# A change to a kernel

A Trainium2 kernel in Tile. Each change is traced through the code before it is run; then its result is given, and at the end why.

## The inputs

From the reference program:

~~~python
kernel_name = 'mk_rec_standalone_d1_rec_9f20fc'
def setup_inputs(seed: int = 0):
    np.random.seed(seed)
    _w = jnp.asarray
    def _rec_inputs():
        import jax
        import jax.numpy as jnp
        _rk = jax.random.key(seed)
        r_sparse_embedding = -9.29491e-06 + 0.100016 * jax.random.normal(jax.random.fold_in(_rk, 1), (1024, 39, 64), jnp.float32)
        return r_sparse_embedding
    r_sparse_embedding = _rec_inputs()
    def _L0_rec_setup():
        import jax, jax.numpy as jnp
        import numpy as np
        B, F, E = (2048, 39, 64)
        HID = [64, 64, 64]
        def _cin_layer(Xk, X0, W, b):
            O = W.shape[0]
            Hk, Fdim = (Xk.shape[1], X0.shape[1])
            Wr = W.reshape(O, Hk, Fdim)
            return jnp.einsum('bhe,bfe,ohf->boe', Xk, X0, Wr) + b[None, :, None]
        key = jax.random.key(seed)
        ks = jax.random.split(key, 10)
        x = jax.random.normal(ks[0], (B, F, E), dtype=jnp.float32) * 0.1
        in0, in12 = (F * F, F * HID[0])
        W0 = jax.random.normal(ks[1], (HID[0], in0), dtype=jnp.float32) * 0.02
        b0 = jnp.zeros((HID[0],), dtype=jnp.float32)
        W1 = jax.random.normal(ks[2], (HID[1], in12), dtype=jnp.float32) * 0.02
        b1 = jnp.zeros((HID[1],), dtype=jnp.float32)
        W2 = jax.random.normal(ks[3], (HID[2], in12), dtype=jnp.float32) * 0.02
        b2 = jnp.zeros((HID[2],), dtype=jnp.float32)
        fc_w = jax.random.normal(ks[4], (1, sum(HID)), dtype=jnp.float32) * 0.05
        fc_b = jnp.zeros((1,), dtype=jnp.float32)
        return {'sparse_embedding': x, 'W0': W0, 'b0': b0, 'W1': W1, 'b1': b1, 'W2': W2, 'b2': b2, 'fc_w': fc_w, 'fc_b': fc_b}
    _L0_rec_all = _L0_rec_setup()
    _L0_rec_in = {k: v for k, v in _L0_rec_all.items() if k in ('W0', 'b0', 'W1', 'b1', 'W2', 'b2', 'fc_w', 'fc_b', )}
    del _L0_rec_all
    return {
        "r_sparse_embedding": r_sparse_embedding,
        "L0_rec_W0": _L0_rec_in["W0"],
        "L0_rec_b0": _L0_rec_in["b0"],
        "L0_rec_W1": _L0_rec_in["W1"],
        "L0_rec_b1": _L0_rec_in["b1"],
        "L0_rec_W2": _L0_rec_in["W2"],
        "L0_rec_b2": _L0_rec_in["b2"],
        "L0_rec_fc_w": _L0_rec_in["fc_w"],
        "L0_rec_fc_b": _L0_rec_in["fc_b"],
    }
~~~

## The kernel

This version passes the check below.

~~~python
from contextlib import ExitStack
import concourse.bass as bass
import concourse.tile as tile
from concourse import mybir
from concourse._compat import with_exitstack
F32 = mybir.dt.float32
I32 = mybir.dt.int32
AF = mybir.ActivationFunctionType
ALU = mybir.AluOpType
AX = mybir.AxisListType
B, F, E, H = 1024, 39, 64, 64
FH = F * H
NG = 3
K = NG * F
STEP = (0, 15, 9, 6)
BASE = (0, 3, 5, 20)
LAST = 11
EXTRA = (None, 6, 17, 28)
NX = 11
HR = 64
PAIRS = ((0, 1), (0, 2), (0, 3), (1, 2), (2, 3), (1, 3))
NPAIR = len(PAIRS)
ORDER = (0, 1, 3, 2, 4, 5)
NCHUNK = NPAIR + 1
MM = 512
SUB = 1024
BLK = 2048
NA = 10
NQ = NA // 2
NW = 20
BB = BLK // E
SB = SUB // E
NBLK = B // BB
FT = F + 1
NTAB = 3
_dist = sorted(
    min(d % F, -d % F)
    for i, k in PAIRS
    for j in range(NG)
    for d in [(STEP[k] - STEP[i]) * j + BASE[k] - BASE[i]]
)
assert sorted(_dist + [LAST]) == list(range(1, F // 2 + 1))
assert max(2 * s + b for s, b in zip(STEP, BASE)) < F
assert K + NX == 128 and EXTRA[1:] == tuple(6 + LAST * i for i in range(3))
@with_exitstack
def cin_kernel(ctx: ExitStack, tc: tile.TileContext, x, w0t, b0, w1, b1, w2, b2, fc_w, fc_b, out):
    nc = tc.nc
    PSUM = bass.MemoryType.PSUM
    DRAM = bass.MemoryType.DRAM
    const = ctx.enter_context(tc.tile_pool(name="const", bufs=1))
    dram = ctx.enter_context(tc.tile_pool(name="dram", bufs=1, space=DRAM))
    prods = ctx.enter_context(tc.tile_pool(name="prods", bufs=4))
    psum = ctx.enter_context(tc.tile_pool(name="psum", bufs=8, space=PSUM))
    ctx.enter_context(tc.manual_schedule())
    xv = x.rearrange("b f e -> f b e")
    xd = [dram.tile([2 * FT, BLK], F32, name=f"xd{k}") for k in range(NTAB)]
    xh = [dram.tile([FT, SUB], F32, name=f"xh{k}") for k in range(2)]
    def bank(name):
        return psum.tile([128, MM], F32, name=name, tag="po")
    def load(n, engine=nc.sync):
        first = n % 2 * FT
        engine.dma_start(
            xd[n // 2 % NTAB][first : first + F].rearrange("f (b e) -> f b e", e=E),
            xv[:, n * BB : (n + 1) * BB, :],
        )
    def gather_rows(dst, table, k):
        nc.gpsimd.indirect_dma_start(
            dst, None, table, bass.IndirectOffsetOnAxis(ap=lists[:, k : k + 1], axis=0)
        )
    def roll(n):
        for i in range(4):
            k = n % 2 * 4 + i
            gather_rows(rt[n % 2][:, i], xd[n // 2 % NTAB][: FT if k < 4 else 2 * FT], k)
    def roll_half(n):
        for k, dst in enumerate((ut, vt)):
            gather_rows(dst[n // 2 % 2], xd[n // 2 % NTAB], 8 + k)
    wa = const.tile([128, NCHUNK, 2 * H], F32, name="wa")
    fc = const.tile([H, 2], F32, name="fc")
    v2 = const.tile([128, 2, H], F32, name="v2")
    bias = const.tile([H, 2], F32, name="bias")
    b0s = const.tile([H, 1], F32, name="b0s")
    fc0s = const.tile([128, 1], F32, name="fc0s")
    fcb = const.tile([1, 1], F32, name="fcb")
    wfin = const.tile([H + F, 1], F32, name="wfin")
    kfin = const.tile([1, 1], F32, name="kfin")
    lists = const.tile([128, 10], I32, name="lists")
    rt = [const.tile([128, 4, BLK], F32, name=f"r{k}") for k in range(2)]
    ut = [const.tile([128, BLK], F32, name=f"u{k}") for k in range(2)]
    vt = [const.tile([128, BLK], F32, name=f"v{k}") for k in range(2)]
    both = const.tile([128, F * FT], F32, name="both")
    pairs = const.tile([128, NCHUNK, 128], F32, name="pairs")
    unit = const.tile([128, 128], F32, name="unit")
    def product(n, c, cols=slice(0, BLK), p=None):
        if p is None:
            p = prods.tile([128, BLK], F32, name="p", tag="p")
        if c < NPAIR:
            i, k = PAIRS[c]
            r = rt[n % 2]
            nc.vector.tensor_tensor(p[:, cols], r[:, i, cols], r[:, k, cols], ALU.mult)
        else:
            nc.vector.tensor_tensor(p, ut[n // 2 % 2], vt[n // 2 % 2], ALU.mult)
        return p
    prep = tc.tile_pool(name="prep", bufs=1)
    with prep as prep:
        w2s = prep.tile([128, FH // 2], F32, name="w2s")
        w1s = prep.tile([128, FH // 2], F32, name="w1s")
        w0s = prep.tile([128, NW * H], F32, name="w0s")
        part = prep.tile([FT, 4 * NA, H], F32, name="part")
        fcrow = prep.tile([128, 3 * H], F32, name="fcrow")
        column = prep.tile([128, 2, 32], F32, name="column")
        fc2 = prep.tile([128, H], F32, name="fc2")
        ones = prep.tile([16, 2, 128], F32, name="ones")
        warm = prep.tile([1, 1], F32, name="warm")
        place = prep.tile([128, 1], I32, name="place")
        apart = prep.tile([128, 128], I32, name="apart")
        shifts = prep.tile([128, 3, 3], F32, name="shifts")
        parity = prep.tile([128, 1], I32, name="parity")
        mask = prep.tile([128, 2], F32, name="mask")
        nc.vector.memset(fcrow, 0.0)
        nc.vector.memset(ones, 1.0)
        nc.vector.memset(fc2, 0.0)
        nc.vector.memset(v2, 0.0)
        nc.vector.memset(warm, 0.0)
        w0v = w0t.rearrange("b a h -> b (a h)")
        layers = fc_w.rearrange("o (k h) -> h (o k)", h=H)
        nc.sync.dma_start(fcrow[0::32], fc_w.to_broadcast([4, 3 * H]))
        nc.scalar.dma_start(w2s, w2.rearrange("o (s n) -> (o s) n", s=2))
        def load_half(k):
            nc.scalar.dma_start(
                xh[k][0:F].rearrange("f (b e) -> b f e", e=E), x[k * SB : (k + 1) * SB]
            )
        load_half(0)
        for s, n in enumerate((NW, F - NW)):
            nc.scalar.dma_start(
                w0s[H * s : H * s + F, 0 : n * H], w0v[:, s * NW * H : (s * NW + n) * H]
            )
        for s in range(2):
            nc.scalar.dma_start(
                w1s[H * s : H * s + H], w1[:, s * FH // 2 : (s + 1) * FH // 2]
            )
        load_half(1)
        nc.gpsimd.iota(place, pattern=[[0, 1]], base=0, channel_multiplier=1)
        for i in range(3):
            for k, by in enumerate((STEP[i + 1], BASE[i + 1], EXTRA[i + 1] - K)):
                nc.gpsimd.memset(shifts[:, k, i : i + 1], float(by))
        for k in range(2):
            nc.gpsimd.dma_start(xh[k][F:FT].rearrange("r (p c) -> p r c", c=128), ones[0:8, 0:1])
        nc.gpsimd.iota(apart, pattern=[[1, 128]], base=0, channel_multiplier=-1)
        nc.scalar.copy(warm, warm)
        pv = [bank("pv") for _ in range(2)]
        pt = [bank("pt") for _ in range(2)] + pv
        idle = bank("idle")
        pw = [bank("pw") for _ in range(2)]
        def spin(n=1, cols=MM // 2):
            for _ in range(n):
                nc.tensor.matmul(
                    idle[:, 0:cols],
                    nc.const_aps.tensor(1.0, (128, 128), F32),
                    nc.const_aps.tensor(1.0, (128, cols), F32),
                    start=True,
                    stop=True,
                )
        spin(4)
        spin(1, MM // 4)
        tmp = prep.tile([128, 16], F32, name="tmp")
        wide = prep.tile([128, 5, 3], F32, name="wide")
        fields_of = prep.tile([128, 6], F32, name="fields_of")
        third = prep.tile([128, 1], I32, name="third")
        used = [0]
        def new():
            used[0] += 1
            return tmp[:, used[0] - 1 : used[0]]
        def step(x, at, by, out=None):
            out = new() if out is None else out
            nc.vector.tensor_scalar(out, x, at, by, ALU.is_ge, ALU.mult)
            return out
        def fused(out, x, scalar, y, op0, op1):
            nc.vector.scalar_tensor_tensor(out, x, scalar, y, op0, op1)
        row, f0, j, extra, t, half, q = new(), new(), new(), new(), new(), new(), new()
        field = [fields_of[:, i : i + 1] for i in range(6)]
        nc.vector.tensor_scalar(third, place, 171, None, ALU.mult)
        nc.vector.tensor_copy(row, place)
        nc.vector.tensor_scalar(parity, place, 1, None, ALU.bitwise_and)
        nc.vector.tensor_scalar(third, third, 9, None, ALU.logical_shift_right)
        for s in range(2):
            nc.vector.tensor_scalar(mask[:, s : s + 1], parity, s, None, ALU.is_equal)
        step(row, K, 1.0, extra)
        nc.vector.tensor_copy(f0, third)
        nc.vector.tensor_scalar(wide[:, 3], shifts[:, 2], row, None, ALU.add)
        fused(j, f0, -float(NG), row, ALU.mult, ALU.add)
        nc.vector.tensor_scalar(wide[:, 0], shifts[:, 1], f0, None, ALU.add)
        nc.vector.tensor_scalar(field[0], f0, float(F), None, ALU.min)
        for quad in range(4):
            rows = slice(32 * quad, 32 * quad + 32)
            at = 2 * H + 16 * quad
            nc.vector.transpose(
                column[rows, 0], fcrow[rows, at : at + 16].unsqueeze(2).to_broadcast([32, 16, 2])
            )
        nc.vector.tensor_scalar(fc2[:, 0::32], mask, column[:, 0, 0:1], None, ALU.mult)
        for quad in range(4):
            rows = slice(32 * quad, 32 * quad + 32)
            at = H + quad % 2 * 32
            nc.vector.transpose(column[rows, 1], fcrow[rows, at : at + 32])
        fused(wide[:, 1], shifts[:, 0], j, wide[:, 0], ALU.mult, ALU.add)
        step(wide[:, 1], F, -float(F), wide[:, 2])
        nc.vector.tensor_tensor(wide[:, 1], wide[:, 1], wide[:, 2], ALU.add)
        nc.vector.tensor_tensor(wide[:, 4], wide[:, 3], wide[:, 1], ALU.subtract)
        fused(fields_of[:, 1:4], wide[:, 4], extra, wide[:, 1], ALU.mult, ALU.add)
        nc.vector.tensor_copy(lists[:, 0:4], fields_of[:, 0:4])
        nc.vector.tensor_scalar(lists[:, 4:8], fields_of[:, 0:4], float(FT), None, ALU.add)
        nc.gpsimd.memset(pairs, 0.0)
        bothv = both.rearrange("p (a b) -> p a b", b=FT)
        nc.gpsimd.memset(bothv[0:H, :, F], 0.0)
        def load_ones(k):
            nc.gpsimd.dma_start(xd[k][F::FT].rearrange("r (p c) -> p r c", c=128), ones)
        load_ones(0)
        nc.vector.tensor_scalar(unit, apart, 0, None, ALU.is_equal)
        halves = [slice(0, SUB), slice(SUB, BLK)]
        for k, cols in enumerate(halves):
            for i in range(3):
                gather_rows(rt[0][:, i, cols], xh[k], i)
            if not k:
                load(1, nc.gpsimd)
        for k, cols in enumerate(halves):
            nc.sync.dma_start(xd[0][0:F, cols], xh[k][0:F])
        gather_rows(rt[0][:, 3], xd[0][:FT], 3)
        blocks = prep.tile([128, 2, 320], F32, name="blocks")
        w2v = w2s.rearrange("p (h f) -> p h f", f=F)
        for k in range(2):
            for u in range(4):
                f0 = u // 2 * 19 + k * 10
                nc.tensor.matmul(
                    pv[k][32 * u : 32 * u + 32, 0:320],
                    fc2[:, u % 2 * 32 : u % 2 * 32 + 32],
                    w2v[:, :, f0 : f0 + 10],
                    start=True,
                    stop=True,
                )
        for s in range(2):
            for k in range(NW // 2):
                n = min(128, (F - NW * s) * H - k * 128)
                nc.tensor.transpose(
                    pw[s][0:n, k * FT : k * FT + F],
                    w0s[H * s : H * s + F, k * 128 : k * 128 + n],
                    unit[H * s : H * s + F, H * s : H * s + F],
                )
        for k in range(2):
            nc.vector.transpose(
                blocks[:, k].rearrange("p (f h) -> p f h", h=32),
                pv[k][:, 0:320].rearrange("p (h f) -> p f h", f=10),
            )
        v2c = blocks.rearrange("h k (f j) -> h (k f) j", j=32)[:, :, 0]
        for s in range(2):
            rows = slice(H * s, H * s + H)
            nc.scalar.copy(v2[rows, s, F:FT], column[rows, 1, 0:1])
        for s in range(2):
            rows = slice(H * s, H * s + H)
            nc.vector.tensor_copy(v2[rows, s, 0:20], v2c[0:H])
            nc.scalar.copy(v2[rows, s, 20:F], v2c[H:128, 1:20])
        step(row, HR, 1.0, half)
        fused(q, half, -float(HR), row, ALU.mult, ALU.add)
        nc.vector.tensor_tensor(field[4], q, step(q, F, -float(F)), ALU.add)
        nc.vector.tensor_tensor(field[4], field[4], step(q, 56, 11.0), ALU.add)
        nc.vector.tensor_scalar(field[5], q, float(F), None, ALU.min)
        fused(t, q, -50.0, step(q, 45, 1.0), ALU.add, ALU.mult)
        for y in (t, step(q, 50, -float(F)), step(q, 56, -6.0)):
            nc.vector.tensor_tensor(field[5], field[5], y, ALU.add)
        nc.vector.tensor_scalar(half, half, float(FT), None, ALU.mult)
        nc.vector.tensor_scalar(lists[:, 8:10], fields_of[:, 4:6], half, None, ALU.add)
        roll_half(0)
        roll(1)
        nc.sync.dma_start(fc0s[H:128], layers[:, 0:1])
        nc.sync.dma_start(b0s, b0.rearrange("(h o) -> h o", o=1))
        for k, t in enumerate((b1, b2)):
            nc.sync.dma_start(bias[:, k : k + 1], t.rearrange("(h o) -> h o", o=1))
            nc.sync.dma_start(fc[:, k : k + 1], layers[:, k + 1 : k + 2])
        nc.sync.dma_start(fcb, fc_b.rearrange("(p o) -> p o", o=1))
        for k in (1, 2):
            load_ones(k)
        load(2, nc.gpsimd)
        load(3, nc.gpsimd)
        copies = (nc.vector.tensor_copy, nc.scalar.copy)
        for k, (a, n) in enumerate(((0, NW), (NW, F - NW))):
            for t in range(2):
                m = (n + 1 - t) // 2
                src = pw[k][H * t : H * t + H, 0 : m * FT].rearrange("h (a b) -> h a b", b=FT)
                copies[k](bothv[0:H, a + t : a + t + 2 * m - 1 : 2, 0:F], src[:, :, 0:F])
        spin()
        w1v = w1s.rearrange("o (h f) -> o h f", f=F)
        groups = [(k, min(NA * k, F - NA)) for k in range(4)]
        for k, a in groups:
            nc.tensor.matmul(
                pt[k][:, 0 : 32 * NA],
                v2.rearrange("o s b -> o (s b)"),
                w1v[:, :, a : a + NA],
                start=True,
                stop=True,
            )
        spin()
        for k, a in groups:
            slots = part[:, NA * k : NA * k + NA].rearrange("b (j t) h -> b t j h", t=2)
            for s in range(2):
                copies[k % 2](
                    slots[:, :, :, 32 * s : 32 * s + 32],
                    pt[k][H * s : H * s + FT, 0 : 32 * NA].rearrange(
                        "b (h t j) -> b t j h", t=2, h=32
                    ),
                )
        turns = pw + pt[0:2]
        for k, a in groups:
            for j in range(NQ):
                nc.tensor.transpose(
                    turns[k][:, j * FT : j * FT + FT],
                    part[:, NA * k + 2 * j : NA * k + 2 * j + 2].rearrange("b a h -> b (a h)"),
                    unit[0:FT, 0:FT],
                )
        for k, a in groups:
            for t in range(2):
                lo = max(NA * k, a + NQ * t)
                n = a + NQ * t + NQ - lo
                copies[k % 2](
                    both[H:128, lo * FT : (lo + n) * FT],
                    turns[k][H * t : H * t + H, (NQ - n) * FT : NQ * FT],
                )
        spin(2)
        first = [prods.tile([128, BLK], F32, name="p", tag="p") for _ in range(3)]
    def weight_rows(c):
        def put(at, by, n, a, b, sa, sb, twice=True):
            out = pairs[:, c, at : at + by * (n - 1) + 1 : by]
            def diagonal(p, q, sp, sq):
                at, by = p * FT + q, sp * FT + sq
                return both[:, at : at + by * (n - 1) + 1 : by]
            if twice:
                nc.vector.tensor_tensor(
                    out, diagonal(a, b, sa, sb), diagonal(b, a, sb, sa), ALU.add
                )
            else:
                nc.scalar.copy(out, diagonal(a, b, sa, sb))
        if c == NPAIR:
            put(0, 1, F, 0, 0, 1, 1, False)
            put(39, 1, 6, 0, F, 1, 0, False)
            put(45, 1, 5, 6, 34, 1, 1)
            put(50, 1, 6, 11, 0, 1, 1)
            put(56, 1, 6, 28, 0, 1, 1)
            nc.vector.tensor_copy(pairs[:, c, HR:], pairs[:, c, 0:HR])
            return
        i, k = PAIRS[c]
        if i == 0:
            put(K, 1, NX, EXTRA[k], F, 1, 0, False)
        elif k - i == 1:
            put(K, 1, NX, EXTRA[i], EXTRA[k], 1, 1)
        for j in range(NG):
            a, b = STEP[i] * j + BASE[i], STEP[k] * j + BASE[k]
            cuts = sorted({0, F - a, F - b, F})
            for lo, hi in zip(cuts, cuts[1:]):
                put(NG * lo + j, NG, hi - lo, (a + lo) % F, (b + lo) % F, 1, 1)
    turned = []
    def weight_turn(c):
        place = len(turned) % 4 * 128
        if not place:
            tr = bank("tr")
        else:
            tr = turned[-1]
        turned.append(tr)
        at = slice(place, place + 128)
        nc.tensor.transpose(tr[:, at], pairs[:, c], unit)
        nc.scalar.copy(wa[:, c], tr[:, at])
    work = ctx.enter_context(tc.tile_pool(name="work", bufs=2))
    sums = const.tile([H + F, B], F32, name="sums")
    po, g = {}, {}
    def multiply(n, c, p, quarters=range(BLK // MM)):
        half = c == NPAIR
        for k in (n, n + 1) if half else (n,):
            if k not in po:
                po[k] = [bank("po") for _ in range(BLK // MM)]
        for m in quarters:
            for h in range(2 if half else 1):
                w = slice(h * HR, (h + 1) * HR) if half else slice(0, 128)
                nc.tensor.matmul(
                    po[n + h][m],
                    wa[w, c, :],
                    p[w, bass.ts(m, MM)],
                    start=c == opens[n + h],
                    stop=c == closes[n + h],
                )
    def fields(n):
        g[n] = []
        h = n % 2 * HR
        for m in range(BLK // SUB):
            gt = work.tile([H + F, SUB], F32, name="g", tag="g")
            nc.scalar.copy(gt[H : H + F], ut[n // 2 % 2][h : h + F, bass.ts(m, SUB)])
            g[n].append(gt)
    def finish(n):
        z = [work.tile([H, SUB], F32, name="z", tag="z") for _ in range(BLK // SUB)]
        for m in range(BLK // MM):
            nc.scalar.activation(
                z[m // 2][:, bass.ts(m % 2, MM)], po[n][m][H:128], AF.Identity, bias=fc0s[H:128]
            )
        for m in range(BLK // MM):
            at = bass.ts(m % 2, MM)
            gt = g[n][m // 2]
            nc.vector.scalar_tensor_tensor(
                gt[0:H, at], po[n][m][0:H], b0s, z[m // 2][:, at], ALU.add, ALU.mult
            )
            if m % 2:
                b_at = n * BB + m // 2 * SB
                nc.vector.tensor_reduce(
                    sums[:, b_at : b_at + SB], gt.rearrange("p (b e) -> p b e", e=E), AX.X, ALU.add
                )
    def finish_quarter(n, m):
        t = work.tile([H, MM], F32, name="zq", tag="zq")
        at = bass.ts(m % 2, MM)
        gt = g[n][m // 2][:, at]
        nc.scalar.activation(t, po[n][m][H:128], AF.Identity, bias=fc0s[H:128])
        nc.vector.scalar_tensor_tensor(gt[0:H], po[n][m][0:H], b0s, t, ALU.add, ALU.mult)
        b_at = n * BB + m * MM // E
        nc.vector.tensor_reduce(
            sums[:, b_at : b_at + MM // E], gt.rearrange("p (b e) -> p b e", e=E), AX.X, ALU.add
        )
    def last_weights(pk):
        nc.tensor.matmul(pk[0:F, 0:1], v2[0:H, 0, 0:F], bias[:, 0:1], start=True, stop=True)
        nc.tensor.matmul(pk[0:1, 1:2], bias[:, 0:1], fc[:, 0:1], start=True, stop=False)
        nc.tensor.matmul(pk[0:1, 1:2], bias[:, 1:2], fc[:, 1:2], start=False, stop=True)
        nc.vector.memset(wfin[0:H], 1.0)
        nc.scalar.copy(wfin[H : H + F], pk[0:F, 0:1])
        nc.scalar.activation(kfin, pk[0:1, 1:2], AF.Identity, bias=fcb, scale=float(E))
    AHEAD = 4
    TAIL = 2
    steps = []
    for n in range(0, NBLK, 2):
        steps += [(n, c) for c in ORDER + (NPAIR,)] + [(n + 1, c) for c in ORDER]
    opens, closes, over = {}, {}, {}
    for at, (n, c) in enumerate(steps):
        for k in (n, n + 1) if c == NPAIR else (n,):
            opens.setdefault(k, c)
            closes[k] = c
            over[k] = at
    over = {at: k for k, at in over.items()}
    p = {}
    for k, (n, c) in enumerate(steps[:3]):
        p[n, c] = first[k]
        if k != 1:
            weight_rows(c)
        if not k:
            weight_turn(c)
            spin()
        if k < 2:
            for m in range(2):
                product(n, c, slice(m * MM, (m + 1) * MM), p[n, c])
                if not k and not m:
                    weight_rows(steps[1][1])
        else:
            product(n, c, halves[0], p[n, c])
    for n, c in steps[:3]:
        product(n, c, halves[1], p[n, c])
    n, c = steps[3]
    weight_rows(c)
    p[n, c] = product(n, c)
    for k, (n, c) in enumerate(steps[:3]):
        multiply(n, c, p[n, c], (0,))
        if k < 2:
            weight_turn(steps[k + 1][1])
        multiply(n, c, p[n, c], (1,))
    for at, (n, c) in enumerate(steps[:-TAIL]):
        if c == 0 and 2 <= n and n + 4 < NBLK:
            load(n + 4)
        quarters = range(BLK // MM)
        if at < 3:
            quarters = quarters[2:]
        if at < NPAIR and at > 1:
            multiply(n, c, p[n, c], quarters[:1])
            weight_turn(steps[at + 1][1])
            quarters = quarters[1:]
        multiply(n, c, p.pop((n, c)), quarters)
        if at == NPAIR - 1:
            fields(0)
        if at == NCHUNK + 2:
            last_weights(bank("pk"))
        if at - 1 in over:
            finish(over[at - 1])
            fields(over[at - 1] + 1)
        if at + AHEAD < len(steps):
            n, c = steps[at + AHEAD]
            if at + AHEAD <= NPAIR:
                weight_rows(c)
            p[n, c] = product(n, c)
            if c == ORDER[-1] and n + 2 < NBLK:
                roll(n + 2)
                if n % 2 == 0:
                    roll_half(n + 2)
                if n < 2:
                    load(n + 4, nc.gpsimd)
    for m in range(BLK // MM):
        for n, c in steps[-TAIL:]:
            multiply(n, c, p[n, c], (m,))
        finish_quarter(NBLK - 1, m)
    y = const.tile([1, B], F32, name="y")
    outv = out.rearrange("b o -> o b")
    done = B - MM // E
    for lo, hi in ((0, MM), (MM, done), (done, B)):
        py = bank("py")[0:1, 0 : hi - lo]
        nc.tensor.matmul(py, wfin, sums[:, lo:hi], start=True, stop=True)
        if hi < B:
            nc.scalar.activation(y[:, lo:hi], py, AF.Identity, bias=kfin)
        else:
            nc.vector.tensor_scalar(y[:, lo:hi], py, kfin, None, ALU.add)
    nc.scalar.dma_start(outv[:, 0:done], y[:, 0:done])
    nc.sync.dma_start(outv[:, done:B], y[:, done:B])
def kernel(
    r_sparse_embedding,
    L0_rec_W0,
    L0_rec_b0,
    L0_rec_W1,
    L0_rec_b1,
    L0_rec_W2,
    L0_rec_b2,
    L0_rec_fc_w,
    L0_rec_fc_b,
):
    import numpy as np
    import concourse.bacc as bacc
    from concourse.bass_utils import run_bass_kernel_spmd
    ins = {
        "x": r_sparse_embedding,
        "w0t": np.asarray(L0_rec_W0).reshape(H, F, F).transpose(2, 1, 0),
        "b0": L0_rec_b0,
        "w1": L0_rec_W1,
        "b1": L0_rec_b1,
        "w2": L0_rec_W2,
        "b2": L0_rec_b2,
        "fc_w": L0_rec_fc_w,
        "fc_b": L0_rec_fc_b,
    }
    nc = bacc.Bacc("TRN2", target_bir_lowering=False, num_devices=1)
    arrays, args = {}, []
    for name, a in ins.items():
        a = np.ascontiguousarray(a)
        arrays[f"in_{name}"] = a
        args.append(
            nc.dram_tensor(f"in_{name}", a.shape, mybir.dt.from_np(a.dtype), kind="ExternalInput").ap()
        )
    args.append(nc.dram_tensor("out_y", (B, 1), F32, kind="ExternalOutput").ap())
    with tile.TileContext(nc) as tc:
        cin_kernel(tc, *args)
    r = run_bass_kernel_spmd(nc, [arrays], core_ids=[0])
    return r.results[0]["out_y"]
~~~

## The check

Each version is built for the chip and then run in the instruction-level simulator with its race detector on. The run must end, and the outputs must be finite and agree with the reference within bounds. A version can fail by a data race, a semaphore race, a deadlock, NaN or inf, wrong values, a read of memory that it has not written, or a refusal by the build. The simulator fills memory that was never written with NaN and refuses most reads of bytes that still belong to an earlier tile. Tile gives a tile its slot at its first write; tiles of one tag take their slots in the order in which the code first writes them, while other ready work may be reordered; a deadlock over slots is found when the kernel is built.

## Change 1, to the kernel above

~~~diff
--- before.py
+++ after.py
@@ -116,7 +116,6 @@
         shifts = prep.tile([128, 3, 3], F32, name="shifts")
         parity = prep.tile([128, 1], I32, name="parity")
         mask = prep.tile([128, 2], F32, name="mask")
-        nc.vector.memset(fcrow, 0.0)
         nc.vector.memset(ones, 1.0)
         nc.vector.memset(fc2, 0.0)
         nc.vector.memset(v2, 0.0)
~~~

### Trace

1. The diff has one hunk. It deletes `nc.vector.memset(fcrow, 0.0)` from the head of the prep block. It touches `fcrow`, a [128, 3*H] = [128, 192] F32 SBUF tile in pool `prep` (bufs=1, its own tag). No PSUM bank, shape, index or other tag changes. The semaphore waits Tile generated around that memset go with it.

2. Remaining writers of `fcrow`. The only one left is `nc.sync.dma_start(fcrow[0::32], fc_w.to_broadcast([4, 3 * H]))`. The slice 0::32 of 128 partitions is rows 0, 32, 64 and 96, each with 192 floats. Rows 1–31, 33–63, 65–95 and 97–127, 124 in all, have no writer. The memset was the only instruction that covered them.

3. Slot and ordering. The DMA is now the first write of `fcrow`, so the slot is given there. Could the DMA now race? Before, it had a write-after-write dependency on the memset; with the memset gone that edge has nothing to order. The transposes read what the DMA wrote, and Tile tracks that read-after-write. No race and no slot cycle follow. The neighbours on VectorE, `memset(ones, 1.0)` and the following memsets, do not touch `fcrow`.

4. First group of readers: `nc.vector.transpose(column[rows, 0], fcrow[rows, at : at + 16].unsqueeze(2).to_broadcast([32, 16, 2]))`, with `rows = slice(32 * quad, 32 * quad + 32)` and `at = 2 * H + 16 * quad`.
   - quad 0: rows 0–31, columns 128–143. Row 0 is written; rows 1–31 are not.
   - quad 1: rows 32–63, columns 144–159. Only row 32 is written.
   - quad 3: rows 96–127, columns 176–191. Only row 96 is written.
   
   Each 32×32 input block therefore has 31 unwritten rows out of 32.

5. Second group: `nc.vector.transpose(column[rows, 1], fcrow[rows, at : at + 32])` with `at = H + quad % 2 * 32`. quad 0 reads columns 64–95 of rows 0–31, quad 1 columns 96–127 of rows 32–63, and quad 3 columns 96–127 of rows 96–127. Again 31 of 32 rows were never written.

6. Do those bytes reach the output? A 32×32 transpose puts input row 0 of the quadrant into output column 0. The consumers are `column[:, 0, 0:1]` in the product with `mask`, and `column[rows, 1, 0:1]` in the copies into `v2[rows, s, F:FT]`. Both take column 0 only, which comes from rows 0, 32, 64 and 96. Columns 1–31 of `column` would hold NaN but have no reader. So `fc2`, `v2` and the final output would keep their correct finite values; wrong values do not follow.

7. Does the lack of a consumer clear the reads? The transpose operand itself spans 32 partitions; the Trainium skill's VectorE page describes its transpose as working on 32×32 blocks, so the whole block is an input. The check names a read of memory the version has not written as a failure in its own right, and unwritten bytes are filled with NaN. The suspicion is followed to a failure at the first transpose, quad 0. Reordering cannot help, since no instruction ever writes those rows.

8. Could the bytes belong to an earlier tile instead? `prep` is opened after the long-lived pools and `fcrow` has one allocation, so nothing shown places an earlier tile there. The bytes are plainly unwritten either way.

9. Other places that might have leaned on the memset. `fc2`, `v2`, `ones` and `warm` keep their own memsets. `blocks` comes from `pv[k][:, 0:320]`, whose 128 rows are all written by four matmuls of 32 rows. `fc2[:, 0::32]` fills columns 0 and 32, and the rest stay zero. These close.

10. Forecast: timing, slots and the final numbers are untouched, yet eight transposes read 124 rows of `fcrow` that nothing writes. This is certain on every schedule. The first fault to be met should be the never-written read at the first `nc.vector.transpose`. A NaN report on the transposed block is the nearest alternative description of the same fault, and a pass would require the simulator to tolerate unused NaN lanes.

Verdict before the run: it reads memory that it has not written, or goes out of bounds (chance of passing: 7 in 100).

### Result

The version read memory that it had not written, or went out of bounds.

~~~text
RuntimeError: Attempt to read data for sbuf tensor fcrow_99 (id: 29) accessed memory that's partially uninitialized
~~~

## Trying a fix

Steps 2, 4 and 7 found this fault: the message's `fcrow_99`, "partially uninitialized", is the tile whose 124 rows lost their only writer. A repair that keeps the eight transposes must write them first; widening the existing broadcast does so without the memset.

~~~diff
--- before.py
+++ after.py
@@ -123,5 +123,5 @@
         w0v = w0t.rearrange("b a h -> b (a h)")
         layers = fc_w.rearrange("o (k h) -> h (o k)", h=H)
-        nc.sync.dma_start(fcrow[0::32], fc_w.to_broadcast([4, 3 * H]))
+        nc.sync.dma_start(fcrow, fc_w.to_broadcast([128, 3 * H]))
         nc.scalar.dma_start(w2s, w2.rearrange("o (s n) -> (o s) n", s=2))
         def load_half(k):
~~~

One DMA now writes all 128 rows and 192 columns, so both transpose groups read written bytes. Column 0 of each transposed block still comes from rows 0, 32, 64 and 96, which hold the same `fc_w` values, and the other columns have no reader. No space or slot is added. The small new risk is the broadcast over 128 partitions instead of 4: the source is only read repeatedly, and each destination element is named once. Chance of passing: 95 in 100.

The patched version passed the check.

The pass confirms that no refused read remains once one DMA fills all 128 partitions of `fcrow`; the patched version was not run on a chip. The patch cures the fault: the 124 rows now hold real `fc_w` values, and the memset stays deleted. It gives up the sparse transfer, since the DMA now writes 24,576 floats in place of 768. Columns 0–63 are written too, though no transpose reads them.

## Why change 1 failed

The deciding rule comes from the stated check, which names a read of memory that the version has not written: a VectorE transpose that reads unwritten memory fails, whether or not the result is used. In the passing kernel `nc.vector.memset(fcrow, 0.0)` protected these lines by covering every row that the sparse DMA left out. The message names no instruction; likely the first transpose into `column[rows, 0]` was refused.

On a chip the result should stay right (not run): a transpose puts input row 0 of each quadrant in output column 0, and only `column[:, 0, 0:1]` and `column[rows, 1, 0:1]` are read. The stale bytes land in columns that nothing uses, so only the checker objects.

The trace in hindsight. Steps 2, 4, 5 and 7 decided it and hold. Step 6's consumers are the only two readers of `column`. The result bears step 7 out: the checker does not wait for a consumer of the junk columns. It also settles step 10's alternative, since the report is an uninitialized read and not NaN. Step 10's claim that timing is untouched is too strong: the diff removes a VectorE instruction and the wait of the DMA on it, as steps 1 and 3 say, but the failure does not turn on that. That the first transpose of quad 0 is the one refused stays likely and no more. Step 7 took the 32×32 blocks from a skill page and the failure itself from the stated check. No second fault was named, and the pass of the patched version showed none.

To carry over. When a memset or any other write to a tile is deleted, compare the bytes that the remaining writers cover before each read with the full operand of that reader, a 32×32 transpose included, even where only one output column is used.
